# A change to a kernel

A Trainium2 kernel in raw Bass. Each change is traced through the code before it is run; then its result is given, and at the end why.

## The inputs

The reference program's inputs, by name, type and shape:

~~~text
x: float32 [4096, 128]
adj: float32 [4096, 4096]
L0_gnn_W1: float32 [128, 16]
L0_gnn_W2: float32 [16, 128, 128]
L0_gnn_b: float32 [16, 128]
L0_ffn_W_fx: float32 [512, 128]
L0_ffn_b_fx: float32 [512]
L0_ffn_W_x: float32 [512, 128]
L0_ffn_b_x: float32 [512]
L0_ffn_W_slice: float32 [64, 64]
L0_ffn_b_slice: float32 [64]
L0_ffn_temperature: float32 [1, 8, 1, 1]
L0_ffn_hy_in_w: float32 [1168, 512]
L0_ffn_hy_conv_w: float32 [640, 3]
L0_ffn_hy_conv_b: float32 [640]
L0_ffn_hy_dt_bias: float32 [8]
L0_ffn_hy_A_log: float32 [8]
L0_ffn_hy_D: float32 [8]
L0_ffn_hy_fcD_w: float32 [8, 512]
L0_ffn_hy_norm_w: float32 [512]
L0_ffn_hy_out_w: float32 [512, 512]
L0_ffn_out_w: float32 [128, 512]
L0_ffn_out_b: float32 [128]
L1_gnn_x2: float32 [4096, 128]
L1_gnn_eps1: float32 [1]
L1_gnn_eps2: float32 [1]
L1_gnn_W1: float32 [3, 128, 128]
L1_gnn_b1: float32 [3, 128]
L1_gnn_W2: float32 [3, 128, 128]
L1_gnn_b2: float32 [3, 128]
L1_gnn_Wm: float32 [128, 256]
L1_gnn_bm: float32 [128]
L1_ffn_Wr: float32 [128, 8]
L1_ffn_br: float32 [8]
L1_ffn_ln_g: float32 [8, 128]
L1_ffn_ln_b: float32 [8, 128]
L1_ffn_W1: float32 [8, 128, 512]
L1_ffn_b1: float32 [8, 512]
L1_ffn_W2: float32 [8, 512, 128]
L1_ffn_b2: float32 [8, 128]
~~~

## The kernel

This version passes the check below. Parts that the changes do not touch are left out, as marked.

~~~python
import concourse.bass as bass
from concourse import mybir
from contextlib import ExitStack
F32 = mybir.dt.float32
F32R = mybir.dt.float32r
ALU = mybir.AluOpType
ACT = mybir.ActivationFunctionType
AX = mybir.AxisListType.X
P = 128
N = 4096
D = 128
BW = 512
NB = N // BW
NT = N // P
TB = BW // P
UJ = 2
NU = NT // UJ
UW = UJ * BW
RING = 4
LEAD = 3
KG = 16
HEADS, HP, G = 8, 64, 64
HG = HEADS * G
HB = HG // P
DI = HEADS * HP
NIN = 2 * DI + 2 * 64 + 2 * HEADS
E = 8
HID = 512
HC = HID // P
STEPS = E * HC
VBANKS = ((3, 4), (1, 7))
TW = D + 1
EPS = 1e-5
CW = P + 8 * 64 + 64 + P + 64
def build_network(nc, A, out_t, scratch_xn, scratch_w):
    ctx = ExitStack()
    with ctx:
        sems = {}
        def sem(name):
            if name not in sems:
                sems[name] = ctx.enter_context(nc.semaphore(name))
            return sems[name]
        T = {}
        def overlay(nbytes, *groups):
            for group in groups:
                with ExitStack() as st:
                    for name, shape, dt in group:
                        T[name] = st.enter_context(nc.sbuf_tensor("t_" + name, shape, dt))
            ctx.enter_context(nc.sbuf_tensor(f"region_{groups[0][0][0]}", [P, nbytes // 4], F32))
# ... lines 50 to 86 left out
        for name, shape in [("ident", [P, P]), ("stat", [P, TB, 6]), ("mv", [P, TB, 2]), ("ve", [P, TB]),
# ... lines 88 to 90 left out
            T[name] = ctx.enter_context(nc.sbuf_tensor("t_" + name, shape, F32))
# ... lines 92 to 103 left out
        ps = ctx.enter_context(nc.psum_tensor("ps", [P, 8, 512], F32))
        at = [0]
        def hs(n):
            at[0] += n
            return hsc[:, at[0] - n:at[0]]
# ... lines 109 to 136 left out
        MIXER = ["den", "rden", "norm", "slices_ps", "slices", "st_ps", "st", "in_ps", "pad", "tap0", "tap1", "tap2",
# ... lines 138 to 141 left out
        def mixer_after(eng, step):
            eng.wait_ge(sem("mixer"), MIXER.index(step) + 1)
        def mixer_done(ins):
            ins.then_inc(sem("mixer"), 1)
        block = ctx.enter_context(nc.Block())
        def lo_sem(u):
            return sem("rest_pool") if u % 4 == 3 else sem("rest_dve")
        def lo_val(blk, u):
            return 4 * blk + u // 4 + 1 if u % 4 == 3 else 12 * blk + 3 * (u // 4) + u % 4 + 1
        def before(blk, u, n):
            return (blk, u - n) if u >= n else (None if isinstance(blk, int) and blk == 0 else (blk - 1, u - n + NU))
        def after(blk, u, n):
            return (blk, u + n) if u + n < NU else (blk + 1, u + n - NU)
        def split_act(act, blk, u):
            s = u % RING
            act.wait_ge(sem(f"raw_in{s}"), 16 * (4 * blk + u // 4 + 1))
            prev = before(blk, u, RING)
            if prev:
                act.wait_ge(sem("unit_used"), NU * prev[0] + prev[1] + 1)
            nc.scalar.activation(ah[:, s, :], raw[:, s, :], ACT.Copy).then_inc(sem("rounded"), 1)
        def split_rest(eng, which, blk, u):
            if (u % 4 == 3) != (which is nc.gpsimd):
                return
            s = u % RING
            eng.wait_ge(sem("rounded"), NU * blk + u + 1)
            which.tensor_tensor(al[:, s, :], raw[:, s, :], ah[:, s, :].bitcast(F32), ALU.subtract).then_inc(lo_sem(u), 1)
        def load_unit(sp, blk, ib, u):
            s = u % RING
            prev = before(blk, u, RING)
            if prev:
                sp.wait_ge(lo_sem(prev[1]), lo_val(*prev))
            sp.dma_start(raw[:, s, :], A["adjt"][ib, u]).then_inc(sem(f"raw_in{s}"), 16)
        def mm3(o, wh, wl, mh, ml, start, stop):
            nc.tensor.matmul(o, wh, mh, start=start, stop=False)
            nc.tensor.matmul(o, wh, ml, start=False, stop=False)
            return nc.tensor.matmul(o, wl, mh, start=False, stop=stop)
        def transposes(src, bank, name):
            for q in range(TB):
                last = nc.tensor.transpose(ps[:, bank, q * P:(q + 1) * P], src[:, q * P:(q + 1) * P], ident[:])
            last.then_inc(sem(name), 1)
        def own(ins, tag):
            return ins.then_inc(sem(tag + "_own"), 1)
        def own_step(dve, k, tag, per, n):
            dve.wait_ge(sem(tag + "_own"), per * k + n)
        def ln_stats(dve, k, src, tag, per=5):
            for q in range(TB):
                last = nc.vector.bn_stats(stat[:, q, :], src(q))
            own(last, tag)
            own_step(dve, k, tag, per, 1)
            nc.vector.memset(pause[:], 0.0)
            for q in range(TB):
                last = nc.vector.bn_aggr(mv[:, q, :], stat[:, q, :])
            own(last, tag)
            own_step(dve, k, tag, per, 2)
            nc.vector.tensor_scalar(ve[:], mv[:, :, 1], EPS, None, ALU.add).then_inc(sem(tag + "_ve"), 1)
        def ln_guess(act, k, tag, v, first):
            act.wait_ge(sem(tag + "_ve"), k + 1)
            nc.scalar.activation(lnv[:], v, ACT.Ln).then_inc(sem(tag + "_ln"), 1)
            act.wait_ge(sem(tag + "_ln"), k + 1)
            nc.scalar.activation(first, lnv[:], ACT.Exp, scale=-0.5).then_inc(sem(tag + "_guess"), 1)
        def ln_newton(dve, k, tag, v, first, t1, t2, root, own_tag=None, per=5, n=3):
            o = own_tag or tag
            dve.wait_ge(sem(tag + "_guess"), k + 1)
            own(nc.vector.scalar_tensor_tensor(t1, first, -0.5, first, ALU.mult, ALU.mult), o)
            own_step(dve, k, o, per, n)
            own(nc.vector.tensor_tensor(t2, t1, v, ALU.mult), o)
            own_step(dve, k, o, per, n + 1)
            own(nc.vector.scalar_tensor_tensor(root, t2, 1.5, first, ALU.add, ALU.mult), o)
            own_step(dve, k, o, per, n + 2)
        def ln_apply(src, dst, root, name):
            for q in range(TB):
                last = nc.vector.tensor_scalar(dst(q), src(q), mv[:, q, 0:1], root[:, q:q + 1], ALU.subtract, ALU.mult)
            last.then_inc(sem(name), 1)
        @block.sync
        def _(sp):
            def load(dst, src, name):
                sp.dma_start(dst, src).then_inc(sem(name), 16)
# ... lines 219 to 254 left out
                             (hout[:], A["hout"].rearrange("(b p) n -> p b n", p=P)),
                             (outwt[:], A["outwt"].rearrange("(b p) d -> p b d", p=P)),
                             (normw[:], A["normw"]),
                             (x2raw[:], A["x2"].rearrange("(t p) d -> p t d", p=P))]:
                load(dst, src, "mixer_in")
            mixer_after(sp, "msl")
            def second(blk, ib, begin=0):
                for u in range(begin, NU):
                    load_unit(sp, blk, ib, u)
                    if u == 8:
                        if not isinstance(ib, int) or ib > 0:
                            sp.wait_ge(sem("m1_rest"), ib)
                            sp.wait_ge(sem("m2_rest"), ib)
                            sp.wait_ge(sem("b1_used"), ib)
                        load(m1raw[:], A["m1"][ib], "m_in")
                        load(m2raw[:], A["m2"][ib], "m_in")
            for u in range(RING):
                load_unit(sp, NB, 0, u)
            sp.wait_ge(sem("out_ps"), NB)
# ... lines 274 to 277 left out
            def load_block(b):
                if not isinstance(b, int) or b > 0:
                    sp.wait_ge(sem("wtr_in"), 16 * b)
                    sp.wait_ge(sem("wb_in"), 16 * b)
                    sp.wait_ge(sem("mx_rest"), b)
                sp.wait_ge(sem("xn_stored"), 16 * (b + 1))
                sp.wait_ge(sem("w_stored"), 16 * (b + 1))
                if not isinstance(b, int) or b > 1:
                    sp.wait_ge(sem("weighted"), E * (b - 1))
                    sp.wait_ge(sem("bias2_ps"), b - 1)
# ... lines 288 to 290 left out
            def store_block(b):
                sp.wait_ge(sem("added"), (E - 1) * (b + 1))
                sp.dma_start(out_t[:, bass.ts(b, BW)], total[:]).then_inc(sem("out_done"), 16)
# ... lines 294 to 303 left out
        def _(pe):
            def fold():
                pe.wait_ge(sem("acc_ok"), TB)
                pe.wait_ge(sem("bias_cols"), 1)
                for h in range(HEADS):
                    o, b = HP * (h % 2), h // 2
                    nc.tensor.matmul(ps[:, VBANKS[0][h % 2], b * G:(b + 1) * G], wx[o:o + HP, b, :], wslt[o:o + HP, :],
                                     start=True, stop=True)
                for h in range(HEADS):
                    o, b = HP * (h % 2), h // 2
                    last = nc.tensor.matmul(ps[:, VBANKS[1][h % 2], b * G:(b + 1) * G], bxb[o:o + HP, b, :],
                                            wslt[o:o + HP, :], start=True, stop=True)
                last.then_inc(sem("fold_ps"), 1)
            def h_transposes(b):
                pe.wait_ge(sem("la_xn"), b + 1)
                transposes(h_n[:].rearrange("p a d -> p (a d)"), 0, "h_ps")
            def h_products(b, par, has_next):
                pe.wait_ge(sem("ht_rest"), b + 1)
                if not isinstance(b, int) or b > 0:
                    pe.wait_ge(sem("term_ok"), b)
                for q in range(TB):
# ... lines 325 to 358 left out
            def post1(slot, b):
# ... lines 360 to 377 left out
                if 11 <= slot < 15:
# ... lines 379 to 389 left out
                    last.then_inc(sem("sums_ps"), 1)
            def pass1(ib, first):
                for u in range(NU):
                    s = u % RING
                    pe.wait_ge(lo_sem(u), lo_val(ib, u))
                    for j in range(UJ):
                        jt = u * UJ + j
                        last = mm3(ps[:, ib % 2, :], x0h[:, jt, :], x0l[:, jt, :], ah[:, s, j * BW:(j + 1) * BW],
                                   al[:, s, j * BW:(j + 1) * BW], jt == 0, jt == NT - 1)
                    last.then_inc(sem("unit_used"), 1)
                    if not first:
                        post1(u, ib - 1)
# ... lines 402 to 463 left out
            def deslice(b):
                if not isinstance(b, int) or b >= 2:
                    pe.wait_ge(sem("x2_ok"), b - 1)
                for hb in range(HB):
                    last = nc.tensor.matmul(ps[:, b % 2, :], msl[:, hb * D:(hb + 1) * D], sw_t[:, hb, bass.ts(b, BW)],
                                            start=(hb == 0), stop=(hb == HB - 1))
                last.then_inc(sem("out_ps"), 1)
            def x2_transposes(b):
                pe.wait_ge(sem("x2_ok"), b + 1)
                if not isinstance(b, int) or b > 0:
                    pe.wait_ge(sem("lc_xn"), b)
                for q in range(TB):
                    last = nc.tensor.transpose(ps[:, 2, q * P:(q + 1) * P], g1[:, q * P:(q + 1) * P], ident[:])
                last.then_inc(sem("x2n_ps"), 1)
# ... lines 478 to 484 left out
            def post2(slot, b):
                if 1 <= slot <= 3:
                    layer = slot - 1
                    pe.wait_ge(sem("g_ok"), 2 * (3 * b + layer) + 2)
                    nc.tensor.matmul(ps[:, 4, :], mlp[:, layer, :], g1[:], start=True, stop=True).then_inc(sem("mlp_ps"), 1)
                    nc.tensor.matmul(ps[:, 5, :], mlp[:, 3 + layer, :], g2[:], start=True, stop=True).then_inc(sem("mlp_ps"), 1)
                if slot == 4:
                    pe.wait_ge(sem("g_out"), 2 * b + 2)
                    pe.wait_ge(sem("b1_used"), b + 1)
                    nc.tensor.matmul(ps[:, 6, :], mlp[:, 6, :], g1[:], start=True, stop=False)
                    nc.tensor.matmul(ps[:, 6, :], mlp[:, 7, :], g2[:], start=False, stop=True).then_inc(sem("merge_ps"), 1)
                if slot == 5:
                    pe.wait_ge(sem("x3_ok"), b + 1)
                    for q in range(TB):
                        last = nc.tensor.transpose(ps[:, 7, q * P:(q + 1) * P], g2[:, q * P:(q + 1) * P], ident[:])
                    last.then_inc(sem("x3n_ps"), 1)
                if slot == 8:
                    pe.wait_ge(sem("ld_xn"), b + 1)
                    for q in range(TB):
                        last = nc.tensor.transpose(ps[:, 7, q * P:(q + 1) * P], g1[:, q * P:(q + 1) * P], ident[:])
                    last.then_inc(sem("x3t_ps"), 1)
                if slot == 9:
                    pe.wait_ge(sem("x3t_ok"), b + 1)
                    for q in range(TB):
                        last = nc.tensor.matmul(ps[:, 6, q * E:(q + 1) * E], g2[:, q * P:(q + 1) * P], wr[:], start=True, stop=True)
                    last.then_inc(sem("router_ps"), 1)
                if slot == 11:
                    pe.wait_ge(sem("w_ok"), b + 1)
                    for q in range(TB):
                        last = nc.tensor.transpose(ps[0:E, 7, q * P:(q + 1) * P], rt[:, q, :], ident[:])
                    last.then_inc(sem("wt_ps"), 1)
            def expert_bias(e):
                pe.wait_ge(sem("m_in"), 32 * (e + 1))
                for hc in range(HC):
                    last = nc.tensor.matmul(ps[:, 6, 64 + hc:65 + hc], m1raw[:, hc * P:(hc + 1) * P],
                                            lngb[:, 1, bass.ts(e, 1)], start=True, stop=True)
                last.then_inc(sem("b1_ps"), 1)
            def pass2(blk, ib, first):
                for u in range(NU):
                    s = u % RING
                    pe.wait_ge(lo_sem(u), lo_val(blk, u))
                    for j in range(UJ):
                        jt = u * UJ + j
                        mh, ml = ah[:, s, j * BW:(j + 1) * BW], al[:, s, j * BW:(j + 1) * BW]
                        mm3(ps[:, ib % 2, :], x2h[:, jt, :], x2l[:, jt, :], mh, ml, jt == 0, jt == NT - 1)
                        last = mm3(ps[:, 2 + ib % 2, :], xnh[:, jt, :], xnl[:, jt, :], mh, ml, jt == 0, jt == NT - 1)
                    last.then_inc(sem("unit_used"), 1)
                    if not first:
                        post2(u, ib - 1)
                    if u == 13:
                        expert_bias(ib)
            pe.wait_ge(sem("mlp_in"), 16)
            pe.wait_ge(sem("xn_rest"), NB)
            pe.wait_ge(sem("x2_rest"), 1)
            pass2(NB, 0, True)
            with pe.Fori(1, NB) as ib:
                pass2(ib + NB, ib, False)
            for slot in range(NU):
                post2(slot, NB - 1)
            def up(b, k):
                e, hc = divmod(k, HC)
                if k >= 4 or not isinstance(b, int) or b > 0:
                    pe.wait_ge(sem("gelu_ok"), STEPS * b + k - 3)
                if k == 0:
                    pe.wait_ge(sem("mx_rest"), b + 1)
                cols = bass.ts(b, BW)
                w = slice(hc * P, (hc + 1) * P)
                mm3(ps[:, k % 4, :], m1h[:, e, w], m1l[:, e, w], mxh[:, cols], mxl[:, cols], True, True)\
                    .then_inc(sem("up_ps"), 1)
            def down(b, k):
                e, hc = divmod(k, HC)
                pe.wait_ge(sem("gelu_rest"), STEPS * b + k + 1)
                if hc == 0 and (not isinstance(b, int) or b > 0 or e >= 2):
                    pe.wait_ge(sem("weighted"), E * b + e - 1)
                mm3(ps[:, 4 + e % 2, :], m2h[:, e, hc, :], m2l[:, e, hc, :], geh[:, k % 4, :], gelo[:, k % 4, :],
                    hc == 0, hc == HC - 1).then_inc(sem("down_used"), 1)
            def experts(b, last_block):
                for k in range(STEPS):
                    if k + 3 < STEPS:
                        up(b, k + 3)
                    elif not last_block:
                        up(b + 1, k + 3 - STEPS)
                    if k == 1:
                        pe.wait_ge(sem("wtr_in"), 16 * (b + 1))
                        if not isinstance(b, int) or b > 0:
                            pe.wait_ge(sem("weighted"), E * (b - 1) + 1)
                        nc.tensor.matmul(ps[:, 6, :], b2[:], wtr[:, b % 2, :], start=True, stop=True).then_inc(sem("bias2_ps"), 1)
                    down(b, k)
# ... lines 573 to 582 left out
        def _(act):
# ... lines 584 to 593 left out
            def h_norm(b):
                act.wait_ge(sem("la_shift"), b + 1)
                if not isinstance(b, int) or b > 0:
                    act.wait_ge(sem("h_ps"), b)
                for q in range(TB):
                    last = nc.scalar.activation(h_n[:, q, :], x_n[:, TB * b + q, :], ACT.Identity, bias=nmr[:, q:q + 1],
                                                scale=rs[:, q:q + 1])
                last.then_inc(sem("la_xn"), 1)
            def h_round(b, par):
                act.wait_ge(sem("h_ps"), b + 1)
                nc.scalar.activation(hth[:, par, :], ps[:, 0, :], ACT.Copy).then_inc(sem("ht_round"), 1)
            def x0_round(t, s):
                act.wait_ge(sem("x0_full"), t + 1)
                nc.scalar.activation(x0h[:, t, :], x0f[:, s, :], ACT.Copy).then_inc(sem("x0_round"), 1)
# ... lines 608 to 637 left out
            def post1(slot, b):
# ... lines 639 to 651 left out
                if 12 <= slot < 16:
                    q = slot - 12
                    act.wait_ge(sem("swt_ps"), TB * b + q + 1)
                    nc.scalar.activation(sw_t[:, :, bass.ts(b * TB + q, P)],
                                         ps[:, 5, :].rearrange("p (h n) -> p h n", h=HB), ACT.Copy).then_inc(sem("swt_ok"), 1)
            def pass1(ib, first, last):
                for u in range(NU):
                    nxt = after(ib, u, LEAD)
                    if u + LEAD < NU or not last:
                        split_act(act, *nxt)
                    if not first:
                        post1(u, ib - 1)
            for u in range(LEAD):
# ... lines 665 to 692 left out
            def norm2(b):
                ln_guess(act, b, "lc", ve[:], r0[:])
                act.wait_ge(sem("lc_xn"), b + 1)
                nc.scalar.activation(xnh[:, bass.ts(b, TB), :], g2[:].rearrange("p (t d) -> p t d", t=TB), ACT.Copy)\
                    .then_inc(sem("xn_round"), 1)
# ... lines 698 to 701 left out
            def post2(slot, b):
                if slot == 0:
                    act.wait_ge(sem("unit_used"), NU * NB + NU * (b + 1))
                    if not isinstance(b, int) or b > 0:
                        act.wait_ge(sem("xn_stored"), 16 * b)
                        act.wait_ge(sem("w_stored"), 16 * b)
                    nc.scalar.activation(g1[:], ps[:, 2 + b % 2, :], ACT.Copy, scale=epsb[:, 0:1]).then_inc(sem("g_ok"), 1)
                    nc.scalar.activation(g2[:], ps[:, b % 2, :], ACT.Copy, scale=epsb[:, 1:2]).then_inc(sem("g_ok"), 1)
                if 1 <= slot <= 3:
                    i = slot - 1
                    name = "g_out" if i == 2 else "g_ok"
                    act.wait_ge(sem("mlp_ps"), 6 * b + 2 * i + 1)
                    nc.scalar.activation(g1[:], ps[:, 4, :], ACT.Relu, bias=gbias[:, i:i + 1]).then_inc(sem(name), 1)
                    act.wait_ge(sem("mlp_ps"), 6 * b + 2 * i + 2)
                    nc.scalar.activation(g2[:], ps[:, 5, :], ACT.Relu, bias=gbias[:, 3 + i:4 + i]).then_inc(sem(name), 1)
                if slot == 5:
                    ln_guess(act, b, "ld", ve[:], r0[:])
                if slot == 6:
                    ln_guess(act, b, "le", r4[:], r5[:])
                if slot == 8:
                    act.wait_ge(sem("x3t_ps"), b + 1)
                    act.wait_ge(sem("res3_ok"), b + 1)
                    nc.scalar.activation(g2[:], ps[:, 7, :], ACT.Copy).then_inc(sem("x3t_ok"), 1)
                    act.wait_ge(sem("x3t_ok"), b + 1)
                    act.dma_start(scratch_xn[:, bass.ts(b, BW)], g2[:]).then_inc(sem("xn_stored"), 16)
                if slot == 9:
                    act.wait_ge(sem("router_sub"), b + 1)
                    nc.scalar.activation(rt[:], rt[:], ACT.Exp).then_inc(sem("router_exp"), 1)
                if slot == 12:
                    act.wait_ge(sem("wt_ok"), b + 1)
                    act.dma_start(scratch_w[:, bass.ts(b, BW)], g1[0:E, :]).then_inc(sem("w_stored"), 16)
            def pass2(blk, ib, first, last):
                for u in range(NU):
                    nxt = after(blk, u, LEAD)
                    if u + LEAD < NU or not last:
                        split_act(act, *nxt)
                    if not first:
                        post2(u, ib - 1)
                    if u == 13:
                        act.wait_ge(sem("m_in"), 32 * (ib + 1))
                        nc.scalar.activation(m2h[:, ib, :, :], m2raw[:].rearrange("p (c d) -> p c d", c=HC), ACT.Copy)\
                            .then_inc(sem("m2_round"), 1)
            act.wait_ge(sem("out_ps"), NB)
            act.wait_ge(sem("small_in"), 16 * 13)
            act.wait_ge(sem("eps_ok"), 1)
            for u in range(LEAD):
                split_act(act, NB, u)
            pass2(NB, 0, True, False)
# ... lines 750 to 752 left out
            for slot in range(NU):
                post2(slot, NB - 1)
            def mx_round(b):
                act.wait_ge(sem("xnr_in"), 16 * (b + 1))
                nc.scalar.activation(mxh[:, bass.ts(b, BW)], xnr[:], ACT.Copy).then_inc(sem("mx_round"), 1)
            def gelu(b, k):
                act.wait_ge(sem("up_ps"), STEPS * b + k + 1)
                if k >= 4 or not isinstance(b, int) or b > 0:
                    act.wait_ge(sem("gelu_rest"), STEPS * b + k - 3)
                nc.scalar.activation(gel[:, k % 4, :], ps[:, k % 4, :], ACT.Gelu, bias=b1c[:, k:k + 1]).then_inc(sem("gelu_ok"), 1)
            def experts(b, last_block):
                for k in range(STEPS):
                    if k + 2 < STEPS:
                        gelu(b, k + 2)
                    elif not last_block:
                        gelu(b + 1, k + 2 - STEPS)
                    if k == 16 and not last_block:
                        mx_round(b + 1)
            act.wait_ge(sem("unit_used"), 2 * NU * NB)
            act.wait_ge(sem("b1_used"), E)
            mx_round(0)
            gelu(0, 0)
# ... lines 775 to 780 left out
        def _(dve):
            nc.vector.memset(sums[:], 0.0).then_inc(sem("sums_ok0"), 1)
            nc.vector.memset(xn_n[:, :, D:TW], 1.0).then_inc(sem("ones_ok"), 1)
            def la_norm(b, part):
                if part == 0:
                    ln_stats(dve, b, lambda q: x_n[:, b * TB + q, :], "la")
                else:
                    ln_newton(dve, b, "la", ve[:], r0[:], r1[:], r2[:], rs[:])
                    nc.vector.scalar_tensor_tensor(nmr[:], mv[:, :, 0], -1.0, rs[:], ALU.mult, ALU.mult).then_inc(sem("la_shift"), 1)
# ... lines 790 to 798 left out
            def heads(ap):
                return ap.rearrange("p (h g) -> p h g", h=HEADS)
# ... lines 801 to 803 left out
                    def every2(ap):
                        return ap.rearrange("p (i r g) -> p i r g", r=2, g=G)[:, :, r, :]
                    def bank(pair):
                        return ps[:, pair[r], 0:4 * G].rearrange("p (i g) -> p i g", g=G)
# ... lines 808 to 813 left out
            def h_rest(b, par):
                dve.wait_ge(sem("ht_round"), b + 1)
                nc.vector.tensor_tensor(htl[:, par, :], ps[:, 0, :], hth[:, par, :].bitcast(F32), ALU.subtract)\
                    .then_inc(sem("ht_rest"), 1)
            def x0_full(t, s):
                dve.wait_ge(sem("acc_sum"), t + 1)
                dve.wait_ge(sem("tree3"), t + 1)
                if not isinstance(t, int) or t > 3:
                    dve.wait_ge(sem("x0_rest"), t - 3)
                nc.vector.tensor_tensor(x0f[:, s, :], acc[:, s % 2, 0, :], prod[:, s % 2, 0, :], ALU.add).then_inc(sem("x0_full"), 1)
            def x0_rest(t, s):
                dve.wait_ge(sem("x0_round"), t + 1)
                nc.vector.tensor_tensor(x0l[:, t, :], x0f[:, s, :], x0h[:, t, :].bitcast(F32), ALU.subtract).then_inc(sem("x0_rest"), 1)
# ... lines 827 to 873 left out
            def hg(ap):
                return ap.rearrange("p (h g) -> p h g", h=HEADS)
            def post1(slot, b):
# ... lines 877 to 900 left out
                if slot == 15:
# ... lines 902 to 905 left out
                    last.then_inc(sem("sums_ok"), 1)
            def pass1(ib, first, last):
                for u in range(NU):
                    nxt = after(ib, u, LEAD)
                    if u in (0, 2) and not first:
                        post1(u, ib - 1)
                    if u + LEAD < NU or not last:
                        split_rest(dve, nc.vector, *nxt)
                    if u not in (0, 2) and not first:
                        post1(u, ib - 1)
# ... lines 916 to 933 left out
            dve.wait_ge(sem("mixer_in"), 16 * 13)
            nc.vector.tensor_scalar(hvec[:, 1, :], hvec[:, 1, :], 88.0, None, ALU.min).then_inc(sem("alog_min"), 1)
            mixer_after(dve, "slices_ps")
            nc.vector.tensor_copy(slices_t[:], ps[:, 2, :])
# ... lines 938 to 1027 left out
            def x2_block(b):
                dve.wait_ge(sem("out_ps"), b + 1)
                if not isinstance(b, int) or b > 0:
                    dve.wait_ge(sem("x2n_ps"), b)
                    dve.wait_ge(sem("res2_ok"), b)
                nc.vector.scalar_tensor_tensor(g1[:], ps[:, b % 2, :], outb[:], res[:, bass.ts(b, BW)], ALU.add, ALU.add)\
                    .then_inc(sem("x2_ok"), 1)
            def x2_norm(b):
                dve.wait_ge(sem("x2n_ps"), b + 1)
                ln_stats(dve, b, lambda q: ps[:, 2, q * P:(q + 1) * P], "lc")
                ln_newton(dve, b, "lc", ve[:], r0[:], r1[:], r2[:], rs[:])
                ln_apply(lambda q: ps[:, 2, q * P:(q + 1) * P], lambda q: g2[:, q * P:(q + 1) * P], rs, "lc_xn")
                dve.wait_ge(sem("xn_round"), b + 1)
                nc.vector.tensor_tensor(xnl[:, bass.ts(b, TB), :], g2[:].rearrange("p (t d) -> p t d", t=TB),
                                        xnh[:, bass.ts(b, TB), :].bitcast(F32), ALU.subtract).then_inc(sem("xn_rest"), 1)
            dve.wait_ge(sem("res1_ok"), NB)
            x2_block(0)
            x2_norm(0)
            with dve.Fori(1, NB) as b:
                x2_block(b)
                x2_norm(b)
            def e4(ap):
                return ap.rearrange("p q e -> p (q e)")
            def post2(slot, b):
                if slot == 4:
                    dve.wait_ge(sem("merge_ps"), b + 1)
                    nc.vector.scalar_tensor_tensor(g2[:], ps[:, 6, :], bmc[:], res[:, bass.ts(b, BW)], ALU.add, ALU.add)\
                        .then_inc(sem("x3_ok"), 1)
                if slot == 5:
                    dve.wait_ge(sem("x3n_ps"), b + 1)
                    ln_stats(dve, b, lambda q: ps[:, 7, q * P:(q + 1) * P], "ld", 12)
                if slot == 6:
                    ln_newton(dve, b, "ld", ve[:], r0[:], r1[:], r2[:], rs[:], per=12)
                    nc.vector.tensor_tensor(r3[:], rs[:], rs[:], ALU.mult).then_inc(sem("ld_own"), 1)
                    own_step(dve, b, "ld", 12, 6)
                    nc.vector.tensor_tensor(r3[:], r3[:], mv[:, :, 1], ALU.mult).then_inc(sem("ld_own"), 1)
                    own_step(dve, b, "ld", 12, 7)
                    nc.vector.tensor_scalar(r4[:], r3[:], EPS, None, ALU.add).then_inc(sem("le_ve"), 1)
                if slot == 7:
                    ln_newton(dve, b, "le", r4[:], r5[:], r6[:], r7[:], r8[:], "ld", 12, 8)
                    nc.vector.tensor_tensor(r6[:], rs[:], r8[:], ALU.mult).then_inc(sem("ld_own"), 1)
                    nc.vector.tensor_tensor(r7[:], r4[:], r8[:], ALU.mult).then_inc(sem("ld_own"), 1)
                    own_step(dve, b, "ld", 12, 12)
                    ln_apply(lambda q: ps[:, 7, q * P:(q + 1) * P], lambda q: g1[:, q * P:(q + 1) * P], r6, "ld_xn")
                if slot == 9:
                    dve.wait_ge(sem("router_ps"), b + 1)
                    pr = ps[:, 6, 0:TB * E].rearrange("p (q e) -> p q e", q=TB)
                    nc.vector.tensor_tensor(rt[:], pr, r7[:].unsqueeze(2).to_broadcast([P, TB, E]), ALU.mult).then_inc(sem("router_own"), 1)
                    own_step(dve, b, "router", 12, 1)
                    nc.vector.tensor_tensor(rt[:], rt[:], brb[:].unsqueeze(1).to_broadcast([P, TB, E]), ALU.add).then_inc(sem("router_own"), 1)
                    own_step(dve, b, "router", 12, 2)
                    nc.vector.tensor_reduce(rq[:], rt[:], AX, ALU.max).then_inc(sem("router_own"), 1)
                    own_step(dve, b, "router", 12, 3)
                    nc.vector.tensor_tensor(rt[:], rt[:], rq[:].unsqueeze(2).to_broadcast([P, TB, E]), ALU.subtract)\
                        .then_inc(sem("router_sub"), 1)
                if slot == 10:
                    dve.wait_ge(sem("router_exp"), b + 1)
                    dve.wait_ge(sem("x3t_ok"), b + 1)
                    other = rt[:].unsqueeze(2).to_broadcast([P, TB, E, E])
                    own = rt[:].unsqueeze(3).to_broadcast([P, TB, E, E])
                    gt = ps[:, 7, 0:256].rearrange("p (q e f) -> p q e f", q=TB, e=E)
                    eq = ps[:, 7, 256:512].rearrange("p (q e f) -> p q e f", q=TB, e=E)
                    lowb = low[:].rearrange("p (e f) -> p e f", e=E).unsqueeze(1).to_broadcast([P, TB, E, E])
                    nc.vector.tensor_tensor(gt, other, own, ALU.is_gt).then_inc(sem("router_own"), 1)
                    nc.vector.tensor_tensor(eq, other, own, ALU.is_equal).then_inc(sem("router_own"), 1)
                    own_step(dve, b, "router", 12, 4)
                    nc.vector.tensor_reduce(rkg[:], gt, AX, ALU.add).then_inc(sem("router_own"), 1)
                    own_step(dve, b, "router", 12, 5)
                    nc.vector.tensor_tensor(eq, eq, lowb, ALU.mult).then_inc(sem("router_own"), 1)
                    own_step(dve, b, "router", 12, 7)
                    nc.vector.tensor_reduce(rke[:], eq, AX, ALU.add).then_inc(sem("router_own"), 1)
                    own_step(dve, b, "router", 12, 8)
                    own_step(dve, b, "router", 12, 6)
                    nc.vector.tensor_tensor(rkg[:], rkg[:], rke[:], ALU.add).then_inc(sem("router_own"), 1)
                    own_step(dve, b, "router", 12, 9)
                    nc.vector.scalar_tensor_tensor(e4(rt[:]), e4(rkg[:]), 2.0, e4(rt[:]), ALU.is_lt, ALU.mult).then_inc(sem("router_own"), 1)
                    own_step(dve, b, "router", 12, 10)
                    nc.vector.tensor_reduce(rq[:], rt[:], AX, ALU.add).then_inc(sem("router_own"), 1)
                    own_step(dve, b, "router", 12, 11)
                    nc.vector.reciprocal(rq[:], rq[:]).then_inc(sem("router_own"), 1)
                    own_step(dve, b, "router", 12, 12)
                    nc.vector.tensor_tensor(rt[:], rt[:], rq[:].unsqueeze(2).to_broadcast([P, TB, E]), ALU.mult).then_inc(sem("w_ok"), 1)
                if slot == 11:
                    dve.wait_ge(sem("wt_ps"), b + 1)
                    nc.vector.tensor_copy(g1[0:E, :], ps[0:E, 7, :]).then_inc(sem("wt_ok"), 1)
            def expert_weights(e):
                dve.wait_ge(sem("m_in"), 32 * (e + 1))
                g = lngb[:, 0, bass.ts(e, 1)]
                nc.vector.tensor_scalar(m1h[:, e, :], m1raw[:], g, None, ALU.mult).then_inc(sem("m1_round"), 1)
                dve.wait_ge(sem("m1_round"), e + 1)
                nc.vector.scalar_tensor_tensor(m1l[:, e, :], m1raw[:], g, m1h[:, e, :].bitcast(F32), ALU.mult, ALU.subtract)\
                    .then_inc(sem("m1_rest"), 1)
                dve.wait_ge(sem("m2_round"), e + 1)
                nc.vector.tensor_tensor(m2l[:, e, :, :], m2raw[:].rearrange("p (c d) -> p c d", c=HC),
                                        m2h[:, e, :, :].bitcast(F32), ALU.subtract).then_inc(sem("m2_rest"), 1)
                dve.wait_ge(sem("b1_ps"), e + 1)
                nc.vector.tensor_tensor(b1c[:, bass.ts(e, HC)], ps[:, 6, 64:64 + HC], b1c[:, bass.ts(e, HC)], ALU.add)\
                    .then_inc(sem("b1_used"), 1)
            def pass2(blk, ib, first, last):
                for u in range(NU):
                    nxt = after(blk, u, LEAD)
                    if u + LEAD < NU or not last:
                        split_rest(dve, nc.vector, *nxt)
                    if not first:
                        post2(u, ib - 1)
                    if u == 14:
                        expert_weights(ib)
            dve.wait_ge(sem("res2_ok"), NB)
            for u in range(LEAD):
                split_rest(dve, nc.vector, NB, u)
            pass2(NB, 0, True, False)
            with dve.Fori(1, NB - 1) as ib:
                pass2(ib + NB, ib, False, False)
            pass2(2 * NB - 1, NB - 1, False, True)
            for slot in range(NU):
                post2(slot, NB - 1)
            def split(b, k):
                dve.wait_ge(sem("gelu_ok"), STEPS * b + k + 1)
                if k >= 4 or not isinstance(b, int) or b > 0:
                    dve.wait_ge(sem("down_used"), STEPS * b + k - 3)
                nc.vector.tensor_copy(geh[:, k % 4, :], gel[:, k % 4, :]).then_inc(sem("gelu_round"), 1)
                dve.wait_ge(sem("gelu_round"), STEPS * b + k + 1)
                nc.vector.tensor_tensor(gelo[:, k % 4, :], gel[:, k % 4, :], geh[:, k % 4, :].bitcast(F32), ALU.subtract)\
                    .then_inc(sem("gelu_rest"), 1)
            def weigh(b, e):
# ... lines 1153 to 1155 left out
                if e >= 2:
                    dve.wait_ge(sem("added"), (E - 1) * b + max(1, e - 2))
                elif not isinstance(b, int) or b > 0:
                    dve.wait_ge(sem("added"), (E - 1) * b)
                ins = nc.vector.tensor_tensor(wy[:, e % 2, :], ps[:, 4 + e % 2, :], wb[:, b % 2, e, :], ALU.mult)
# ... lines 1161 to 1168 left out
            def mx_rest(b):
                dve.wait_ge(sem("mx_round"), b + 1)
                nc.vector.tensor_tensor(mxl[:, bass.ts(b, BW)], xnr[:], mxh[:, bass.ts(b, BW)].bitcast(F32), ALU.subtract)\
                    .then_inc(sem("mx_rest"), 1)
            def experts(b, last_block):
                for k in range(STEPS):
                    if k + 2 < STEPS:
                        split(b, k + 2)
                    elif not last_block:
                        split(b + 1, k + 2 - STEPS)
                    if k % HC == HC - 1:
                        weigh(b, k // HC)
                    if k == 17 and not last_block:
                        mx_rest(b + 1)
            dve.wait_ge(sem("res3_ok"), NB)
# ... lines 1184 to 1191 left out
        def _(pool):
            def tree(b):
                for q in range(TB):
                    t, s = TB * b + q, q % 2
                    pool.wait_ge(sem("prod_ok"), t + 1)
                    nc.gpsimd.tensor_tensor(prod[:, s, 0:4, :], prod[:, s, 0:4, :], prod[:, s, 4:8, :], ALU.add).then_inc(sem("tree1"), 1)
                    pool.wait_ge(sem("tree1"), t + 1)
                    nc.gpsimd.tensor_tensor(prod[:, s, 0:2, :], prod[:, s, 0:2, :], prod[:, s, 2:4, :], ALU.add).then_inc(sem("tree2"), 1)
                    pool.wait_ge(sem("acc_ok"), t + 1)
                    nc.gpsimd.tensor_tensor(acc[:, s, 0, :], acc[:, s, 0, :], acc[:, s, 1, :], ALU.add).then_inc(sem("acc_sum"), 1)
                    pool.wait_ge(sem("tree2"), t + 1)
                    nc.gpsimd.tensor_tensor(prod[:, s, 0, :], prod[:, s, 0, :], prod[:, s, 1, :], ALU.add).then_inc(sem("tree3"), 1)
            with pool.Fori(0, NB) as b:
                tree(b)
            def post1(slot, b):
                if 6 <= slot < 10:
                    q = slot - 6
                    pool.wait_ge(sem("lg_max"), TB * b + q + 1)
                    nc.gpsimd.tensor_tensor(hg(lg[:, q, :]), hg(lg[:, q, :]), smx[:, q, :].unsqueeze(2).to_broadcast([P, HEADS, G]),
                                            ALU.subtract).then_inc(sem("lg_sub"), 1)
                if 9 <= slot < 13:
                    q = slot - 9
                    pool.wait_ge(sem("lg_rec"), TB * b + q + 1)
                    nc.gpsimd.tensor_tensor(hg(lg[:, q, :]), hg(lg[:, q, :]), sden[:, q, :].unsqueeze(2).to_broadcast([P, HEADS, G]),
                                            ALU.mult).then_inc(sem("sw_ok"), 1)
            def hg(ap):
                return ap.rearrange("p (h g) -> p h g", h=HEADS)
            def pass1(ib, first, last):
                for u in range(NU):
                    nxt = after(ib, u, LEAD)
                    if u + LEAD < NU or not last:
                        split_rest(pool, nc.gpsimd, *nxt)
                    if not first:
                        post1(u, ib - 1)
            pass1(0, True, False)
# ... lines 1227 to 1231 left out
            pool.wait_ge(sem("x2_round"), 1)
            nc.gpsimd.tensor_tensor(x2l[:], x2raw[:], x2h[:].bitcast(F32), ALU.subtract).then_inc(sem("x2_rest"), 1)
            def norm2(b):
                pool.wait_ge(sem("x2_ok"), b + 1)
                nc.gpsimd.tensor_copy(res[:, bass.ts(b, BW)], g1[:]).then_inc(sem("res2_ok"), 1)
            norm2(0)
            with pool.Fori(1, NB) as b:
                norm2(b)
            def post2(slot, b):
                if slot == 4:
                    pool.wait_ge(sem("x3_ok"), b + 1)
                    nc.gpsimd.tensor_copy(res[:, bass.ts(b, BW)], g2[:]).then_inc(sem("res3_ok"), 1)
            def pass2(blk, ib, first, last):
                for u in range(NU):
                    nxt = after(blk, u, LEAD)
                    if u + LEAD < NU or not last:
                        split_rest(pool, nc.gpsimd, *nxt)
                    if not first:
                        post2(u, ib - 1)
            pass2(NB, 0, True, False)
            with pool.Fori(1, NB - 1) as ib:
                pass2(ib + NB, ib, False, False)
            pass2(2 * NB - 1, NB - 1, False, True)
            for slot in range(NU):
                post2(slot, NB - 1)
            def add(b):
                for e in range(1, E):
                    pool.wait_ge(sem("weighted"), E * b + e + 1)
                    if e > 1:
                        pool.wait_ge(sem("added"), (E - 1) * b + e - 1)
                    elif not isinstance(b, int) or b > 0:
                        pool.wait_ge(sem("out_done"), 16 * b)
                    nc.gpsimd.tensor_tensor(total[:], wy[:, 0, :] if e == 1 else total[:], wy[:, e % 2, :], ALU.add)\
                        .then_inc(sem("added"), 1)
            add(0)
            with pool.Fori(1, NB) as b:
                add(b)
def kernel(**inputs):
# ... lines 1270 to 1276 left out
    for m in range(6):
        w, c = (P, m * P) if m < 4 else (64, DI + (m - 4) * 64)
        conv[:w, m, 0:3] = v[f + "hy_conv_w"][c:c + w]
        conv[:w, m, 3] = v[f + "hy_conv_b"][c:c + w]
# ... lines 1281 to 1286 left out
    low = np.tile(np.tril(np.ones((E, E), np.float32), -1).reshape(1, 64), (P, 1))
    cst = np.concatenate([np.eye(P, dtype=np.float32), np.tile(own, (1, HEADS)), first_off, side, low], 1)
# ... lines 1289 to 1311 left out
    ins = {k: nc.dram_tensor("in_" + k, a.shape, F32, kind="ExternalInput").ap() for k, a in arrays.items()}
    out_t = nc.dram_tensor("out_t", (D, N), F32, kind="ExternalOutput").ap()
    scratch_xn = nc.dram_tensor("scratch_xn", (D, N), F32).ap()
    scratch_w = nc.dram_tensor("scratch_w", (E, N), F32).ap()
# ... lines 1316 to 1319 left out
~~~

## The check

Each version is built for the chip and then run in the instruction-level simulator with its race detector on. The run must end, and the outputs must be finite and agree with the reference within bounds. A version can fail by a data race, a semaphore race, a deadlock, NaN or inf, wrong values, a read of memory that it has not written, or a refusal by the build. The simulator fills memory that was never written with NaN and refuses most reads of bytes that still belong to an earlier tile.

## Change 1, to the kernel above

~~~diff
--- before.py
+++ after.py
@@ -498,17 +498,17 @@
                     for q in range(TB):
                         last = nc.tensor.transpose(ps[:, 7, q * P:(q + 1) * P], g2[:, q * P:(q + 1) * P], ident[:])
                     last.then_inc(sem("x3n_ps"), 1)
-                if slot == 8:
+                if slot == 9:
                     pe.wait_ge(sem("ld_xn"), b + 1)
                     for q in range(TB):
                         last = nc.tensor.transpose(ps[:, 7, q * P:(q + 1) * P], g1[:, q * P:(q + 1) * P], ident[:])
                     last.then_inc(sem("x3t_ps"), 1)
-                if slot == 9:
+                if slot == 11:
                     pe.wait_ge(sem("x3t_ok"), b + 1)
                     for q in range(TB):
                         last = nc.tensor.matmul(ps[:, 6, q * E:(q + 1) * E], g2[:, q * P:(q + 1) * P], wr[:], start=True, stop=True)
                     last.then_inc(sem("router_ps"), 1)
-                if slot == 11:
+                if slot == 14:
                     pe.wait_ge(sem("w_ok"), b + 1)
                     for q in range(TB):
                         last = nc.tensor.transpose(ps[0:E, 7, q * P:(q + 1) * P], rt[:, q, :], ident[:])
@@ -714,20 +714,20 @@
                     nc.scalar.activation(g1[:], ps[:, 4, :], ACT.Relu, bias=gbias[:, i:i + 1]).then_inc(sem(name), 1)
                     act.wait_ge(sem("mlp_ps"), 6 * b + 2 * i + 2)
                     nc.scalar.activation(g2[:], ps[:, 5, :], ACT.Relu, bias=gbias[:, 3 + i:4 + i]).then_inc(sem(name), 1)
-                if slot == 5:
+                if slot == 6:
                     ln_guess(act, b, "ld", ve[:], r0[:])
-                if slot == 6:
+                if slot == 7:
                     ln_guess(act, b, "le", r4[:], r5[:])
-                if slot == 8:
+                if slot == 10:
                     act.wait_ge(sem("x3t_ps"), b + 1)
                     act.wait_ge(sem("res3_ok"), b + 1)
                     nc.scalar.activation(g2[:], ps[:, 7, :], ACT.Copy).then_inc(sem("x3t_ok"), 1)
                     act.wait_ge(sem("x3t_ok"), b + 1)
                     act.dma_start(scratch_xn[:, bass.ts(b, BW)], g2[:]).then_inc(sem("xn_stored"), 16)
-                if slot == 9:
+                if slot == 12:
                     act.wait_ge(sem("router_sub"), b + 1)
                     nc.scalar.activation(rt[:], rt[:], ACT.Exp).then_inc(sem("router_exp"), 1)
-                if slot == 12:
+                if slot == 15:
                     act.wait_ge(sem("wt_ok"), b + 1)
                     act.dma_start(scratch_w[:, bass.ts(b, BW)], g1[0:E, :]).then_inc(sem("w_stored"), 16)
             def pass2(blk, ib, first, last):
@@ -1049,27 +1049,27 @@
             def e4(ap):
                 return ap.rearrange("p q e -> p (q e)")
             def post2(slot, b):
-                if slot == 4:
+                if slot == 5:
                     dve.wait_ge(sem("merge_ps"), b + 1)
                     nc.vector.scalar_tensor_tensor(g2[:], ps[:, 6, :], bmc[:], res[:, bass.ts(b, BW)], ALU.add, ALU.add)\
                         .then_inc(sem("x3_ok"), 1)
-                if slot == 5:
+                if slot == 6:
                     dve.wait_ge(sem("x3n_ps"), b + 1)
                     ln_stats(dve, b, lambda q: ps[:, 7, q * P:(q + 1) * P], "ld", 12)
-                if slot == 6:
+                if slot == 7:
                     ln_newton(dve, b, "ld", ve[:], r0[:], r1[:], r2[:], rs[:], per=12)
                     nc.vector.tensor_tensor(r3[:], rs[:], rs[:], ALU.mult).then_inc(sem("ld_own"), 1)
                     own_step(dve, b, "ld", 12, 6)
                     nc.vector.tensor_tensor(r3[:], r3[:], mv[:, :, 1], ALU.mult).then_inc(sem("ld_own"), 1)
                     own_step(dve, b, "ld", 12, 7)
                     nc.vector.tensor_scalar(r4[:], r3[:], EPS, None, ALU.add).then_inc(sem("le_ve"), 1)
-                if slot == 7:
+                if slot == 8:
                     ln_newton(dve, b, "le", r4[:], r5[:], r6[:], r7[:], r8[:], "ld", 12, 8)
                     nc.vector.tensor_tensor(r6[:], rs[:], r8[:], ALU.mult).then_inc(sem("ld_own"), 1)
                     nc.vector.tensor_tensor(r7[:], r4[:], r8[:], ALU.mult).then_inc(sem("ld_own"), 1)
                     own_step(dve, b, "ld", 12, 12)
                     ln_apply(lambda q: ps[:, 7, q * P:(q + 1) * P], lambda q: g1[:, q * P:(q + 1) * P], r6, "ld_xn")
-                if slot == 9:
+                if slot == 12:
                     dve.wait_ge(sem("router_ps"), b + 1)
                     pr = ps[:, 6, 0:TB * E].rearrange("p (q e) -> p q e", q=TB)
                     nc.vector.tensor_tensor(rt[:], pr, r7[:].unsqueeze(2).to_broadcast([P, TB, E]), ALU.mult).then_inc(sem("router_own"), 1)
@@ -1080,7 +1080,7 @@
                     own_step(dve, b, "router", 12, 3)
                     nc.vector.tensor_tensor(rt[:], rt[:], rq[:].unsqueeze(2).to_broadcast([P, TB, E]), ALU.subtract)\
                         .then_inc(sem("router_sub"), 1)
-                if slot == 10:
+                if slot == 13:
                     dve.wait_ge(sem("router_exp"), b + 1)
                     dve.wait_ge(sem("x3t_ok"), b + 1)
                     other = rt[:].unsqueeze(2).to_broadcast([P, TB, E, E])
@@ -1107,7 +1107,7 @@
                     nc.vector.reciprocal(rq[:], rq[:]).then_inc(sem("router_own"), 1)
                     own_step(dve, b, "router", 12, 12)
                     nc.vector.tensor_tensor(rt[:], rt[:], rq[:].unsqueeze(2).to_broadcast([P, TB, E]), ALU.mult).then_inc(sem("w_ok"), 1)
-                if slot == 11:
+                if slot == 15:
                     dve.wait_ge(sem("wt_ps"), b + 1)
                     nc.vector.tensor_copy(g1[0:E, :], ps[0:E, 7, :]).then_inc(sem("wt_ok"), 1)
             def expert_weights(e):
@@ -1126,9 +1126,12 @@
             def pass2(blk, ib, first, last):
                 for u in range(NU):
                     nxt = after(blk, u, LEAD)
+                    early = u in (5, 7, 8)
+                    if early and not first:
+                        post2(u, ib - 1)
                     if u + LEAD < NU or not last:
                         split_rest(dve, nc.vector, *nxt)
-                    if not first:
+                    if not early and not first:
                         post2(u, ib - 1)
                     if u == 14:
                         expert_weights(ib)
@@ -1238,7 +1241,7 @@
             with pool.Fori(1, NB) as b:
                 norm2(b)
             def post2(slot, b):
-                if slot == 4:
+                if slot == 6:
                     pool.wait_ge(sem("x3_ok"), b + 1)
                     nc.gpsimd.tensor_copy(res[:, bass.ts(b, BW)], g2[:]).then_inc(sem("res3_ok"), 1)
             def pass2(blk, ib, first, last):
~~~

### Trace

**Step 1. The diff by hunk.**
- PE `post2`: the x3t transposes (bank 7, `g1`) move 8 to 9. The router matmuls (bank 6, columns 0:32, `g2`) move 9 to 11. The `rt` transposes (bank 7, rows 0:E, wait `w_ok`) move 11 to 14.
- ACT `post2`: guess "ld" 5 to 6, guess "le" 6 to 7, x3t copy and store (`g2`, `xn_stored`) 8 to 10, Exp on `rt` 9 to 12, weight store (`g1[0:E]`, `w_stored`) 12 to 15.
- DVE `post2`: x3 (`g2`, bank 6) 4 to 5, stats (bank 7) 5 to 6, Newton "ld" 6 to 7, Newton "le" and apply (`g1`) 7 to 8, router head (bank 6, `rt`) 9 to 12, ranking (bank 7) 10 to 13, copy to `g1` 11 to 15.
- DVE `pass2`: for u in 5, 7, 8 `post2` runs before `split_rest`.
- Pool `post2`: the `res` copy of `g2` moves 4 to 6.

No shape, semaphore name or increment count changes.

**Step 2. Can the new order of slots 4 to 8 deadlock?**
Take block b during pass ib = b+1. PE slot 4 needs `b1_used` >= b+1, given by DVE's `expert_weights(b)` at u = 14 of the previous pass, and posts `merge_ps`. DVE at u = 5 waits for that before splitting unit 8. PE reaches slot 4 with unit 4, which DVE split at u = 1, so no circle arises.

PE slot 5 waits `x3_ok` from DVE slot 5, and unit 5 was split at DVE u = 2. DVE u = 6 first splits unit 9; ACT rounds unit 9 after `unit_used` for unit 5, and PE increments that before `post2(5)`. DVE slot 6 then meets `x3n_ps`.

ACT slot 6 waits `ld_ve` from DVE slot 6. DVE slot 7 (early) waits `ld_guess` from ACT slot 6. ACT u = 7 needs `unit_used` of unit 6, split at DVE u = 3, then takes `le_ve`. DVE slot 8 (early) waits `le_guess`. PE needs units 7 (Pool u = 4) and 8 (DVE u = 5), both earlier. This part advances.

**Step 3. Slots 9 to 15.**
PE slot 9 waits `ld_xn` from DVE slot 8; unit 9 came at DVE u = 6. ACT slot 10 needs `unit_used` of unit 9, incremented before PE's slot 9 wait, then `x3t_ps`. Its `res3_ok` comes from Pool slot 6, which waits only `x3_ok`. PE slot 11 waits `x3t_ok`; unit 11 comes from Pool u = 8, unit 10 from DVE u = 7.

DVE slot 12 takes `router_ps`, ACT slot 12 takes `router_sub`, DVE slot 13 takes `router_exp`. PE slot 14 takes `w_ok`. DVE u = 14 needs `b1_ps` and `m2_round`, both from u = 13 elsewhere. DVE and ACT at u = 15 need `unit_used` of unit 14, given before PE's slot 14. DVE takes `wt_ps`, ACT takes `wt_ok`. After the loop each engine runs slots 0 to 15 in the same dependency order. No deadlock.

**Step 4. Do `g1`, `g2`, `rt` or `res` get overwritten too soon?**
DVE writes x3 into `g2` after `merge_ps`, so PE's merge has read the old `g2`. ACT overwrites `g2` at slot 10 after `x3t_ps` (issued behind PE's x3n reads on the same queue; the tensor engine page says matmuls complete in program order) and after `res3_ok`. `g1` rows 0:E are written after `wt_ps`. Next pass, ACT slot 0 waits `xn_stored` and `w_stored` at 16*b, and the second follows `wt_ok`, hence PE's router reads. DVE next writes `rt` long after its own `wt_ps` wait. All hold, including between slot 15 and the following slot 0.

**Step 5. Bank 7.**
x3n transposes, DVE stats and apply, x3t transposes after `ld_xn`, ACT's copy, DVE's `gt`/`eq` after `x3t_ok`, PE's `rt` transposes after `w_ok`, DVE's copy after `wt_ps`. The next x3n waits the next `x3_ok`, which DVE issues after that copy. Every handover has a wait.

**Step 6. Do the early slots disturb DVE's counters?**
The slots still run in ascending order on DVE. "ld_own" steps remain 1..12 and "router_own" 1..12, at base 12*b. The split order is also unchanged, so `lo_val` keeps its meaning.

**Step 7. Bank 6: who orders `expert_bias` against the router read?**
`expert_bias(ib)` runs on PE at u = 13 and writes `ps[:, 6, 64 + hc:65 + hc]` with `start=True`. DVE reads `pr = ps[:, 6, 0:TB * E]` in slot 12.

Before the change, PE slot 11 executed `pe.wait_ge(sem("w_ok"), b + 1)`, and `w_ok` follows the `pr` read on DVE; the bias at u = 13 was thus behind it. Now that wait stands in slot 14, after the bias.

The remaining PE waits between `router_ps` and the bias are:
- `lo_sem(12)`, from DVE u = 9;
- `lo_sem(13)`, from DVE u = 10;
- `m_in` at 32*(ib+1), whose loads SP issues after `m1_rest`, `m2_rest` and `b1_used` of the previous pass.

All precede DVE's u = 12. With ib = 1, b = 0: `lo_val(9, 13)` = 12*9 + 9 + 1 + 1 = 119, reached at DVE u = 10; `m_in` 64 depends on pass 0 only. Neither covers the read waiting on `router_ps` >= 1. The same holds for every ib from 1 to 7; the tail slots have no bias.

**Step 8. Is that pair a conflict, given disjoint columns?**
Columns 0:32 and 64:68 do not overlap in bytes. The Trainium skill's PSUM page says a TensorE write and a VectorE read on one bank and quadrant collide even at disjoint columns, and that guarding goes by bank and quadrant. Both cover all 128 partitions of bank 6. It adds that `start=True` clears written-bits over the whole 2 KiB bank, columns 0:32 included.

In time the read probably lands first: PE has units 12 and 13, 24 matmuls of 512 columns, between. That is a margin, not an order. A detector that needs overlapping bytes or actual simultaneity would stay silent.

**Step 9. Other uses of bank 6.**
DVE's `b1c` read follows `b1_ps`; the next merge waits `b1_used`, and PE has passed `w_ok` by then. These close.

**Step 10. Forecast.**
Deadlock, buffer reuse and bank 7 all close. One fault remains: moving the `w_ok` wait past u = 13 leaves the bias write in bank 6 unordered with DVE's router read. Values should still be right, so the likely failure is a reported PSUM bank conflict; disjoint columns leave real doubt.

Verdict before the run: it fails with a data race (chance of passing: 36 in 100).

### Result

The version failed with a data race.

~~~text
PsumBankConflict: PSUM bank conflict (core 0): PE WRITE(ps) and the earlier DVE READ(ps) both use PSUM bank 6, partitions 0-31, and nothing orders them: the earlier instruction is DVE instruction #1133 and engine PE is only synchronized with DVE instructions through #1131.
Prior Instruction I-6003 : DVE TensorTensor wait:S[router_ps]>=R[DVE_DVE___fori_5884_i_snap_5887] out=[dt.float32@t_rt_set:[[32, 128], [1, 32]]] in=[dt.float32@ps_set+3072:[[4096, 128], [1, 32]], dt.float32@t_r7_set:[[4, 128], [1, 4], [0, 8]]] op=AluOpType.mult  update:S[router_own]++1
Current Instruction I-1998 :  PE Matmult out=[dt.float32@ps_set+3136:[[4096, 128], [1, 1]]] in=[dt.float32@t_lngb_set:R[PE_tmp_1996][[16, 128], [1, 1]], dt.float32@t_m1raw_set:[[512, 128], [1, 128]]] start_tensor_calc=True stop_tensor_calc=True tile_size=(128, 128) tile_position=(0, 0) 
~~~

## Trying a fix

Step 7 found this fault. DVE #1133 is the first router multiply, reading `ps` bank 6 and updating `router_own`; PE I-1998 is the `expert_bias` matmul, synchronized only through #1131. The bias needs an inherited order after that read: `router_sub`, posted after `own_step` 1, supplies it before u = 14.

~~~diff
--- before.py
+++ after.py
@@ -515,4 +515,6 @@
                     last.then_inc(sem("wt_ps"), 1)
             def expert_bias(e):
+                if not isinstance(e, int) or e > 0:
+                    pe.wait_ge(sem("router_sub"), e)
                 pe.wait_ge(sem("m_in"), 32 * (e + 1))
                 for hc in range(HC):
~~~

In pass ib the read belongs to block ib - 1, whose `router_sub` brings the count to ib, so the bias follows the read; pass 0 has none to follow. The new risk is a circle, but DVE slot 12 needs only PE slot 11 and units already consumed, and ACT takes `router_sub` in slot 12 without posting anything DVE needs for it. The first report may still hide another fault, though steps 4 to 6 found none. Chance of passing: 90 in 100.

The patched version passed the check.

The pass confirms that `router_sub` orders the bias behind the router read, without the circle that the forecast feared; the patched version was not run on a chip. The patch cures the fault and keeps every moved slot. It waits through three further DVE instructions, add, maximum and subtract, where `router_own` at 12*e - 11 would cover the read alone. That overlap with the bias is given up.

## Why change 1 failed

The deciding rule goes by bank and quadrant, whatever the columns; it stands in the message and in the Trainium skill's PSUM page. Before the change PE slot 11 waited for `w_ok`, which follows the router read on DVE, and so stood ahead of the bias at `u == 13`. The change moves that wait to slot 14, behind the bias. On a chip, harm comes if the two accesses coincide; no run shows how often.

The trace in hindsight. Step 7 decided it and named the pair; step 8 gave the right rule. One detail in step 7 is false: "`m_in` 64 depends on pass 0 only". In `second`, the loads at `u == 8` stand behind `load_unit(blk, ib, 8)`, which waits for unit 4 of the same block: with blk 9, `lo_val(9, 4)` = 12*9 + 3 + 0 + 1 = 112, set at DVE u = 1 of that pass. This is still before u = 12, so the conclusion holds.

The doubt in step 8, whether disjoint columns would escape the detector, is settled: they do not. Its guess that the read lands first is borne out by "earlier DVE READ", for the simulator's order only. The failing run stopped at this fault; the patched version then ran to its end, which bears out the closures of deadlock and buffer reuse in steps 2 to 6 as far as the check can see.

To carry over. When software-pipelined slots are shifted, list for each moved wait the later instructions on that engine that it ordered by standing ahead of them. Compare them with the other engines' accesses, by bytes in SBUF and by bank and quadrant in PSUM, where disjoint columns give no protection.
